# A change to a kernel

A Trainium2 kernel in raw Bass. Each change is traced through the code before it is run; then its result is given, and at the end why.

## The inputs

From the reference program:

~~~python
kernel_name = 'mk_xattn_ffn_d1_seqx_r2_bac3b0'
~~~

The reference program's inputs, by name, type and shape:

~~~text
x: float32 [8, 512, 512]
ctx_1024: float32 [8, 512, 512]
L0_xattn_W_proj: float32 [512, 512]
L0_xattn_b_proj: float32 [512]
L0_ffn_wf: float32 [512, 512]
L0_ffn_uf: float32 [512, 512]
L0_ffn_bf: float32 [512]
L0_ffn_wi: float32 [512, 512]
L0_ffn_ui: float32 [512, 512]
L0_ffn_bi: float32 [512]
L0_ffn_wc: float32 [512, 512]
L0_ffn_uc: float32 [512, 512]
L0_ffn_bc: float32 [512]
L0_ffn_wo: float32 [512, 512]
L0_ffn_uo: float32 [512, 512]
L0_ffn_bo: float32 [512]
L0_ffn_in_c: float32 [512]
~~~

## The kernel

This version passes the check below. Parts that the changes do not touch are left out, as marked.

~~~python
from contextlib import ExitStack
import concourse.bass as bass
from concourse import mybir
F32 = mybir.dt.float32
F32R = mybir.dt.float32r
ALU = mybir.AluOpType
ACT = mybir.ActivationFunctionType
AX = mybir.AxisListType
P = 128
HEAD = 32
HPG = P // HEAD
WINDOW = 64
KEYS = P + 2 * WINDOW
EPS = 1e-5
NEG = -3.0e38
DMA = 16
def bass_xattn_ffn(nc, x, ctx_rows, ctx_t, w_proj, b_proj, w_gates, u_gates, biases, w_out, u_out,
                   b_out, in_c, out, x1_dram, k_parts, q_parts):
    B, T, D = x.shape
    TT = T // P
    G = D // P
    SCALE = float(HEAD) ** -0.5
    NG = 3
    UNITS = NG * G
    SLOTS = G * TT
    NSTACK = DMA * P // HEAD
    KEY0 = [min(max(P * t - WINDOW, 0), T - KEYS) for t in range(TT)]
    VTILES = [[k // P + c if k % P == 0 else TT + k // P + c for c in range(2)] for k in KEY0]
    NV = 2 * TT - 1
    MASK0 = [WINDOW + KEY0[t] - (P * t - WINDOW) for t in range(TT)]
    MASKW = KEYS + 2 * WINDOW
    QUARTERS = UNITS * G
    HEADQ, SLOTQ = (4, 6, 2), 2
    steps = []
    q = 0
    def cells(n):
        nonlocal q
        for _ in range(n):
            if q < QUARTERS:
                steps.append(("cell", q))
                q += 1
    cells(HEADQ[0])
    steps.append(("norm1", 0))
    cells(HEADQ[1])
    steps.append(("prep", 0))
    cells(HEADQ[2])
    for s in range(SLOTS + 1):
        if s > 0:
            steps.append(("turn", s - 1))
        if s < SLOTS:
            steps.append(("score", s))
            if s % TT == 1 and s // TT + 1 < G:
                steps.append(("prep", s // TT + 1))
        else:
            steps.append(("weights", 0))
        cells(SLOTQ // 2)
# ... lines 57 to 62 left out
    steps.append(("state", 0))
    for t in range(TT):
        steps.append(("proj", t))
        if t > 0:
            steps.append(("turn2", t - 1))
    steps.append(("turn2", TT - 1))
    attn_kinds = ("norm1", "prep", "turn", "score", "value", "norm", "weights", "proj", "turn2")
    cell_kinds = ("cell", "state")
    chunks = [(g, u, k) for g in range(NG) for u in range(2) for k in range(G)]
    NCH = len(chunks)
    WPS = NCH // (SLOTS - TT)
    with ExitStack() as ctx:
        def sb(name, shape, dt):
            return ctx.enter_context(nc.sbuf_tensor(name, shape, dt))
        def pb(name):
            return ctx.enter_context(nc.psum_tensor(name, [P, 512], F32))
        def sem(name):
            return ctx.enter_context(nc.semaphore(name))
        gate_w = sb("gate_w", [P, NG, 2, 2, G, D], F32R)
        key_stack = sb("key_stack", [P, 2, HPG, T], F32R)
        query_stack = sb("query_stack", [P, HPG, T], F32R)
        x2t_hi = sb("x2t_hi", [P, G, T], F32R)
        x2t_lo = sb("x2t_lo", [P, G, T], F32R)
        xa = sb("xa", [P, G, T], F32)
        state = sb("state", [P, G, T], F32)
        state_hi = sb("state_hi", [P, G, T], F32R)
        state_lo = sb("state_lo", [P, G, T], F32R)
# ... lines 90 to 96 left out
        stage_lo = stage[:, 1, :]
        xr = sb("xr", [P, 2, D], F32)
        x2 = sb("x2", [P, D], F32)
        recip_sb = x2
        ident = sb("ident", [P, P], F32)
        rowsum = sb("rowsum", [P, TT, HPG], F32)
        recip = sb("recip", [P, TT, P], F32)
# ... lines 104 to 106 left out
        c0 = sb("c0", [P, G], F32)
# ... lines 108 to 113 left out
        mv2 = sb("mv2", [P, 2], F32)
        ve2 = sb("ve2", [P, 1], F32)
        rs2 = sb("rs2", [P, 1], F32)
# ... lines 117 to 119 left out
        ps_v = pb("ps_v")
        ps_x = pb("ps_x")
        ps_d = [pb("ps_d0"), pb("ps_d1")]
        ps_proj = ps_s + ps_t
        x_in = sem("x_in"); k_in = sem("k_in"); v_in = [sem("v_in0"), sem("v_in1")]
        k_out = sem("k_out"); q_out = sem("q_out"); k_stacked = sem("k_stacked"); q_stacked = [sem("q_stacked0"), sem("q_stacked1")]
        xr_in = [sem("xr_in0"), sem("xr_in1")]; x1_out = [sem("x1_out0"), sem("x1_out1")]
        w_in = [sem(f"w_in{i}") for i in range(G)]
# ... lines 128 to 133 left out
        x2_done = sem("x2_done"); x2_lo = sem("x2_lo"); w_lo = sem("w_lo")
        in_gate = sem("in_gate"); kept = sem("kept"); cell = sem("cell"); c_lo = sem("c_lo")
        bias_half = sem("bias_half"); c_init = sem("c_init")
        k_hi = sem("k_hi"); q_hi = sem("q_hi"); expd = sem("expd"); turned_a = sem("turned_a")
        recip_out = sem("recip_out"); x2_hi = sem("x2_hi"); w_hi = sem("w_hi")
        gated = sem("gated"); c_hi = sem("c_hi")
        q_turned = sem("q_turned"); scored = sem("scored"); turned = sem("turned")
        valued = sem("valued"); spread = sem("spread"); projected = sem("projected")
        x2_turned = sem("x2_turned"); gate_sum = sem("gate_sum")
        passed = sem("passed")
        e = {n: sem("e_" + n) for n in (
            "raw_in", "hi", "lo", "base_mm", "base", "stat", "aggr", "var", "rstd", "x2",
            "turned", "x2hi", "x2lo", "mm", "sum", "tanh", "out", "bo_in")}
        probs_w = probs[:, :, :, :].rearrange("p a h k -> p (a h k)").rearrange("p (k n) -> p k n", k=G)
        e_x_in = [sem(f"e_x_in{t}") for t in range(TT)]
        e_stored = [sem(f"e_stored{t}") for t in range(TT)]
        block = ctx.enter_context(nc.Block())
        def at(eng, s, per, b, k):
            if isinstance(b, int):
                if per * b + k > 0:
                    eng.wait_ge(s, per * b + k)
            else:
                eng.wait_ge(s, b * per + k)
                if eng is nc.sync:
                    unregistered(eng)
        def unregistered(eng):
            eng.sem_inc(passed, 1)
        def bodies(eng, body):
            body(0, attn_kinds, None)
            body(1, attn_kinds + cell_kinds, 0)
            with eng.Fori(2, B) as b:
                body(b, attn_kinds + cell_kinds, b - 1)
            body(B, cell_kinds, B - 1)
        @block.sync
        def _(sp):
            x_v = x.rearrange("b (t p) (g c) -> b t p g c", p=P, c=P)
            def load_x(b):
                at(sp, projected, TT, b, 0)
                for t in range(TT):
                    sp.dma_start(xa[:, :, t * P:(t + 1) * P], x_v[b, t]).then_inc(x_in, DMA)
            def stack(dst, parts, order, cols, s):
                src = parts.rearrange("(h d) s t -> s d h t", h=HPG)
                for r, part in enumerate(order):
                    sp.dma_start(dst[HEAD * r:HEAD * (r + 1), :, cols].bitcast(F32),
                                 src[part, :, :, cols]).then_inc(s, DMA)
            def body(b, kinds, _):
                first = isinstance(b, int) and b == 0
                for kind, n in steps:
                    if kind not in kinds:
                        continue
                    if kind == "norm1":
                        load_x(b)
                    if kind == "prep":
                        g = n
                        at(sp, q_out, DMA * G, b, DMA * g)
                        sp.dma_start(stage_lo, ctx_t[b, g * P:(g + 1) * P, :]).then_inc(k_in, DMA)
                        at(sp, valued, SLOTS, b, TT * (g - 1))
                        rows = ctx_rows[b].rearrange("(t p) c -> p t c", p=P)
                        sp.dma_start(values[:, g % 2, 0:TT, :],
                                     rows[:, :, g * P:(g + 1) * P]).then_inc(v_in[g % 2], DMA)
                        rows = ctx_rows[b, WINDOW:T - WINDOW, :].rearrange("(t p) c -> p t c", p=P)
                        sp.dma_start(values[:, g % 2, TT:NV, :],
                                     rows[:, :, g * P:(g + 1) * P]).then_inc(v_in[g % 2], DMA)
                        at(sp, k_lo, G, b, g + 1)
                        at(sp, k_stacked, NSTACK * G, b, NSTACK * g)
                        sp.dma_start(k_parts, stage[:, :, :]).then_inc(k_out, DMA)
                        at(sp, k_out, DMA * G, b, DMA * (g + 1))
                        at(sp, scored, 2 * SLOTS, b, 2 * TT * (g - 1))
                        stack(key_stack[:, g % 2], k_parts, (0, 1, 0, 1), slice(0, T), k_stacked)
                        at(sp, q_lo, G, b, g + 1)
                        for landed in q_stacked:
                            at(sp, landed, NSTACK * G, b, NSTACK * g)
                        sp.dma_start(q_parts, stage[:, :, :]).then_inc(q_out, DMA)
                        at(sp, q_out, DMA * G, b, DMA * (g + 1))
                        for half_ in range(2):
                            at(sp, scored, 2 * SLOTS, b, 2 * (TT * (g - 1) + TT // 2 * (half_ + 1)))
                            stack(query_stack, q_parts, (0, 0, 1, 1), slice(half_ * T // 2, (half_ + 1) * T // 2), q_stacked[half_])
                        if first and g == 0:
                            load_weights(0, G)
                    if kind == "value" and first and n >= TT:
                        s = n - TT
                        load_weights(WPS * s + G, min(WPS * (s + 1) + G, NCH))
                    if kind == "weights":
                        at(sp, turned, 2 * SLOTS, b, 2 * SLOTS)
                        sp.dma_start(probs_w, w_proj.rearrange("(k p) n -> p k n", p=P)).then_inc(proj_in, DMA)
                    if kind == "proj":
                        t = n
                        at(sp, x1_out[t % 2], DMA * TT // 2, b, DMA * (t // 2))
                        at(sp, x2_done, TT, b, t - 1)
                        sp.dma_start(xr[:, t % 2, :], x[b, t * P:(t + 1) * P, :]).then_inc(xr_in[t % 2], DMA)
            def load_weights(n0, n1):
                for n in range(n0, n1):
                    at(sp, w_lo, 0, 0, n - G + 1)
                    gt, u, k = chunks[n]
                    sp.dma_start(state[:, n % G, :], (u_gates if u else w_gates)[gt][k * P:(k + 1) * P, :])\
                      .then_inc(w_in[n % G], DMA)
            for gt in range(NG):
                sp.dma_start(bias[:, gt, :], biases[gt]).then_inc(const_in, DMA)
            sp.dma_start(c0[:, :], in_c).then_inc(const_in, DMA)
            sp.dma_start(bp_row[:, :], b_proj.partition_broadcast(P)).then_inc(bp_in, DMA)
# ... lines 234 to 241 left out
            def last(b):
                for t in range(TT):
                    if isinstance(b, int) and b == 0:
                        if t == 0:
                            sp.wait_ge(e["lo"], 2 * G)
                    else:
                        at(sp, e_stored[t], DMA, b, 0)
                    sp.dma_start(xa[:, t, :], x1_dram[b, t * P:(t + 1) * P, :]).then_inc(e_x_in[t], DMA)
                    if t >= 2:
                        store(b, t - 2)
                store(b, TT - 2)
                store(b, TT - 1)
            def store(b, t):
                at(sp, e["out"], TT, b, t + 1)
                sp.dma_start(out[b, t * P:(t + 1) * P, :], xa[:, t, :]).then_inc(e_stored[t], DMA)
            last(0)
            with sp.Fori(1, B) as b:
# ... lines 259 to 262 left out
        def _(pool):
            pool.memset(ident[:, :], 0.0).then_inc(consts, 1)
            pool.memset(mask[:, :], 0.0).then_inc(consts, 1)
            pool.memset(half[:, :], -0.5).then_inc(consts, 1)
# ... lines 267 to 273 left out
                               base=3 * WINDOW, pattern=[[-1, MASKW]], channel_multiplier=1).then_inc(consts, 1)
            pool.wait_ge(bp_in, DMA)
            def body(b, kinds, _):
                if "prep" not in kinds:
                    return
                at(pool, var1, 1, b, 1)
                pool.tensor_tensor(rs1[:, :], ve1[:, :], half[:, :], ALU.pow).then_inc(rstd1, 1)
                for t in range(TT):
                    at(pool, xr_in[t % 2], DMA * TT // 2, b, DMA * (t // 2 + 1))
                    pool.tensor_tensor(xr[:, t % 2, :], xr[:, t % 2, :], bp_row[:, :], ALU.add)\
                        .then_inc(xr_ready, 1)
                    at(pool, var2, TT, b, t + 1)
                    pool.tensor_tensor(rs2[:, :], ve2[:, :], half[:, 0:1], ALU.pow).then_inc(rstd2, 1)
                    at(pool, x1_done, TT, b, t + 1)
                    pool.dma_start(x1_dram[b, t * P:(t + 1) * P, :], xr[:, t % 2, :]).then_inc(x1_out[t % 2], DMA)
            bodies(pool, body)
            def last(b):
                for t in range(TT):
                    at(pool, e["var"], TT, b, t + 1)
                    pool.tensor_tensor(rs2[:, :], ve2[:, :], half[:, 0:1], ALU.pow).then_inc(e["rstd"], 1)
                    if t > 0:
                        total(b, t - 1)
                total(b, TT - 1)
            def total(b, t):
                at(pool, e["tanh"], TT, b, t + 1)
                pool.tensor_tensor(xa[:, t, :], xa[:, t, :], gate[:, t % 2, :], ALU.add).then_inc(e["out"], 1)
            last(0)
            with pool.Fori(1, B) as b:
                last(b)
        @block.tensor
        def _(pe):
            def product(ps, lhs, rhs, start, stop):
                pe.matmul(ps, lhs[0], rhs[0], start=start, stop=False)
                pe.matmul(ps, lhs[0], rhs[1], start=False, stop=False)
                return pe.matmul(ps, lhs[1], rhs[0], start=False, stop=stop)
            pe.wait_ge(consts, 4)
            def body(b, kinds, bc):
                first = isinstance(b, int) and b == 0
                for kind, n in steps:
                    if kind not in kinds:
                        continue
                    if kind == "prep":
                        g = n
                        if g == 0:
                            at(pe, ln1, TT, b, TT)
# ... lines 319 to 323 left out
                        for t in range(TT):
                            mm = pe.transpose(ps_x[:, t * P:(t + 1) * P], xa[:, g, t * P:(t + 1) * P], ident[:, :])
                        mm.then_inc(q_turned, 1)
                    elif kind == "score":
                        g, t = n // TT, n % TT
# ... lines 329 to 372 left out
                    elif kind == "norm":
# ... lines 374 to 379 left out
                        for t in range(TT):
                            mm = pe.transpose(ps_x[:, t * P:(t + 1) * P],
                                              recip[:, t, :],
                                              ident[:, :])
                        mm.then_inc(spread, 1)
                    elif kind == "proj":
                        t = n
# ... lines 387 to 392 left out
                        for k in range(G):
                            mm = pe.matmul(ps_proj[t][:, :], xa[:, k, t * P:(t + 1) * P], probs_w[:, k, :],
                                           start=(k == 0), stop=(k == G - 1))
                        mm.then_inc(projected, 1)
                    elif kind == "turn2":
                        t = n
# ... lines 399 to 401 left out
                        else:
                            at(pe, x2_lo, TT, b, t)
                        for k in range(G):
                            mm = pe.transpose(ps_x[:, k * P:(k + 1) * P], x2[:, k * P:(k + 1) * P], ident[:, :])
                        mm.then_inc(x2_turned, 1)
                    elif kind == "cell":
                        u, k = n // G, n % G
                        m, gt = u // NG, u % NG
                        if n == 0:
                            if isinstance(bc, int) and bc == 0:
                                pe.wait_ge(w_lo, NCH)
                            at(pe, x2_lo, TT, bc, TT)
                            at(pe, x2_hi, TT, bc, TT)
                            at(pe, c_hi, G, bc, G)
                            at(pe, c_lo, G, bc, G)
                        if k == 0:
                            at(pe, gated, UNITS, bc, max(u - 1, 0))
                        cols = slice(m * P, (m + 1) * P)
                        ps = ps_d[u % 2][:, :]
                        product(ps, (gate_w[:, gt, 0, 0, k, cols], gate_w[:, gt, 0, 1, k, cols]),
                                (x2t_hi[:, k, :], x2t_lo[:, k, :]), k == 0, False)
                        mm = product(ps, (gate_w[:, gt, 1, 0, k, cols], gate_w[:, gt, 1, 1, k, cols]),
                                     (state_hi[:, k, :], state_lo[:, k, :]), False, k == G - 1)
                        if k == G - 1:
                            mm.then_inc(gate_sum, 1)
            bodies(pe, body)
            pe.wait_ge(e["lo"], 2 * G)
            pe.wait_ge(e["hi"], 2 * G)
            at(pe, c_lo, G, B, G)
            for t in range(TT):
                for k in range(G):
                    mm = product(ps_proj[t][:, :], (state_hi[:, k, t * P:(t + 1) * P], state_lo[:, k, t * P:(t + 1) * P]),
                                 (gate_w[:, 0, 1, 0, k, :], gate_w[:, 0, 1, 1, k, :]), k == 0, k == G - 1)
                mm.then_inc(e["base_mm"], 1)
            def last(b):
                def turn(t):
                    at(pe, e["x2"], TT, b, t + 1)
                    at(pe, e["x2lo"], TT, b, t)
                    for k in range(G):
                        mm = pe.transpose(ps_x[:, k * P:(k + 1) * P], x2[:, k * P:(k + 1) * P], ident[:, :])
                    mm.then_inc(e["turned"], 1)
                def mms(t):
                    at(pe, e["x2lo"], TT, b, t + 1)
                    at(pe, e["x2hi"], TT, b, t + 1)
                    at(pe, e["sum"], TT, b, t - 1)
                    for k in range(G):
                        mm = product(ps_d[t % 2][:, :], (x2t_hi[:, k, t * P:(t + 1) * P], x2t_lo[:, k, t * P:(t + 1) * P]),
                                     (gate_w[:, 0, 0, 0, k, :], gate_w[:, 0, 0, 1, k, :]), k == 0, k == G - 1)
                    mm.then_inc(e["mm"], 1)
                turn(0)
                for t in range(TT):
# ... lines 453 to 459 left out
        def _(act):
            def split_weights(n0, n1):
                for n in range(n0, n1):
                    gt, u, k = chunks[n]
                    act.wait_ge(w_in[n % G], DMA * (n // G + 1))
                    act.activation(gate_w[:, gt, u, 0, k, :], state[:, n % G, :], ACT.Copy,
                                   scale=0.5 if u else 1.0).then_inc(w_hi, 1)
            def body(b, kinds, bc):
                first = isinstance(b, int) and b == 0
                for kind, n in steps:
                    if kind not in kinds:
                        continue
                    if kind == "prep":
                        g = n
                        at(act, k_in, DMA * G, b, DMA * (g + 1))
                        act.activation(stage_hi, stage_lo, ACT.Copy).then_inc(k_hi, 1)
                        at(act, q_turned, G, b, g + 1)
                        at(act, k_out, DMA * G, b, DMA * (g + 1))
                        act.activation(stage_hi, ps_x[:, :], ACT.Copy).then_inc(q_hi, 1)
                    elif kind == "score":
                        at(act, nmax, SLOTS, b, n + 1)
                        for h in range(HPG):
                            at(act, inv, SLOTS, b, n - TT + 1)
                            row = probs[:, n % 2, h, :]
                            act.activation(row, row, ACT.Exp, bias=negmax[:, n % 2, h:h + 1], scale=SCALE,
                                           accum_out=rowsum[:, n % TT, h:h + 1]).then_inc(expd, 1)
                    elif kind == "turn":
                        at(act, turned, 2 * SLOTS, b, 2 * n + 1)
                        at(act, valued, SLOTS, b, n)
                        act.activation(probs_t[:, 0:HPG, :], ps_t[0][:, :].rearrange("p (a q) -> p a q", a=HPG),
                                       ACT.Copy).then_inc(turned_a, 1)
                    elif kind == "norm":
                        at(act, spread, G, b, n + 1)
                        at(act, attn_t, G, b, n)
                        at(act, x2_turned, TT, b, 0)
                        act.activation(recip_sb[:, :], ps_x[:, :], ACT.Copy).then_inc(recip_out, 1)
                    elif kind == "turn2":
                        t = n
                        at(act, x2_turned, TT, b, t + 1)
                        if t == 0 and bc is not None:
                            at(act, gate_sum, UNITS, bc, UNITS)
                        act.activation(x2t_hi[:, :, t * P:(t + 1) * P],
                                       ps_x[:, :].rearrange("p (k q) -> p k q", k=G), ACT.Copy).then_inc(x2_hi, 1)
                    elif kind == "cell" and n % G == G - 1:
                        u = n // G
                        m, gt = u // NG, u % NG
                        at(act, gate_sum, UNITS, bc, u + 1)
                        if gt == 2:
                            at(act, in_gate, G, bc, m + 1)
                        else:
                            at(act, cell, G, bc, m)
                        act.activation(gate[:, min(gt, 1), :], ps_d[u % 2][:, :], ACT.Tanh, bias=bias[:, gt, m:m + 1],
                                       scale=1.0 if gt == 0 else 0.5).then_inc(gated, 1)
                    elif kind == "state":
                        for m in range(G):
                            at(act, cell, G, bc, m + 1)
                            at(act, gate_sum, UNITS, bc, UNITS)
                            act.activation(state_hi[:, m, :], state[:, m, :], ACT.Copy).then_inc(c_hi, 1)
                    if first and kind == "value" and n >= TT:
                        split_weights(WPS * (n - TT), WPS * (n - TT + 1))
                if first:
                    for m in range(G):
                        act.wait_ge(c_init, G + m + 1)
                        act.activation(state_hi[:, m, :], state[:, m, :], ACT.Copy).then_inc(c_hi, 1)
                    act.wait_ge(bias_half, 1)
            bodies(act, body)
            at(act, gate_sum, UNITS, B, 0)
            act.wait_ge(e["raw_in"], 2 * DMA)
            for k in range(G):
                act.activation(gate_w[:, 0, 0, 0, k, :], xa[:, k, :], ACT.Copy).then_inc(e["hi"], 1)
            for k in range(G):
                act.activation(gate_w[:, 0, 1, 0, k, :], probs_w[:, k, :], ACT.Copy, scale=0.5).then_inc(e["hi"], 1)
            def last(b):
                for t in range(TT):
                    at(act, e["turned"], TT, b, t + 1)
                    at(act, e["mm"], TT, b, t + 1 - TT)
                    act.activation(x2t_hi[:, :, t * P:(t + 1) * P],
                                   ps_x[:, :].rearrange("p (k q) -> p k q", k=G), ACT.Copy).then_inc(e["x2hi"], 1)
                    if t > 0:
                        tanh(b, t - 1)
                tanh(b, TT - 1)
            def tanh(b, t):
                at(act, e["sum"], TT, b, t + 1)
                act.activation(gate[:, t % 2, :], gate[:, t % 2, :], ACT.Tanh).then_inc(e["tanh"], 1)
# ... lines 544 to 547 left out
        def _(dve):
            dve.wait_ge(const_in, DMA * (NG + 1))
            dve.tensor_scalar(bias[:, 1:NG, :], bias[:, 1:NG, :], 0.5, None, ALU.mult).then_inc(bias_half, 1)
            dve.wait_ge(consts, 6)
            def split_weights(n0, n1):
                for n in range(n0, n1):
                    gt, u, k = chunks[n]
                    dve.wait_ge(w_hi, n + 1)
                    dve.scalar_tensor_tensor(out=gate_w[:, gt, u, 1, k, :], in0=state[:, n % G, :],
                                             scalar=0.5 if u else 1.0,
                                             in1=gate_w[:, gt, u, 0, k, :].bitcast(F32),
                                             op0=ALU.mult, op1=ALU.subtract).then_inc(w_lo, 1)
            def body(b, kinds, bc):
                first = isinstance(b, int) and b == 0
                def norm1():
                    for t in range(TT):
                        at(dve, x_in, DMA * TT, b, DMA * TT)
                        dve.bn_stats(st1[:, t, :], xa[:, :, t * P:(t + 1) * P]).then_inc(stat1, 1)
                    for t in range(TT):
                        at(dve, stat1, TT, b, t + 1)
                        unregistered(dve)
                        dve.bn_aggr(mv1[:, t, :], st1[:, t, :]).then_inc(aggr1, 1)
                    at(dve, aggr1, TT, b, TT)
                    dve.tensor_scalar(ve1[:, :], mv1[:, :, 1], EPS, None, ALU.add).then_inc(var1, 1)
                    at(dve, rstd1, 1, b, 1)
                    for t in range(TT):
                        tile = xa[:, :, t * P:(t + 1) * P]
                        dve.tensor_scalar(tile, tile, mv1[:, t, 0:1], rs1[:, t:t + 1], ALU.subtract, ALU.mult)\
                           .then_inc(ln1, 1)
                for kind, n in steps:
                    if kind not in kinds:
                        continue
                    if kind == "norm1":
                        norm1()
                    elif kind == "prep":
                        g = n
                        at(dve, k_hi, G, b, g + 1)
                        dve.tensor_tensor(stage_lo, stage_lo, stage[:, 0, :],
                                          ALU.subtract).then_inc(k_lo, 1)
                        at(dve, q_hi, G, b, g + 1)
                        dve.tensor_tensor(stage_lo, ps_x[:, :], stage[:, 0, :],
                                          ALU.subtract).then_inc(q_lo, 1)
                    elif kind == "score":
                        g, t = n // TT, n % TT
                        at(dve, turned, 2 * SLOTS, b, 2 * (n - 1))
                        for h in range(HPG):
# ... lines 594 to 596 left out
                            dve.tensor_tensor_reduce(probs[:, n % 2, h, :],
                                                     ps_s[h // 2][:, (h % 2) * KEYS:(h % 2 + 1) * KEYS],
                                                     mask[:, MASK0[t]:MASK0[t] + KEYS], 1.0, NEG,
                                                     ALU.add, ALU.max, rowmax[:, n % 2, h:h + 1]).then_inc(masked, 1)
                        at(dve, masked, HPG * SLOTS, b, HPG * (n + 1))
                        dve.tensor_scalar(negmax[:, n % 2, :], rowmax[:, n % 2, :], -SCALE, None, ALU.mult)\
                           .then_inc(nmax, 1)
                    elif kind == "turn":
                        at(dve, turned, 2 * SLOTS, b, 2 * n + 2)
                        at(dve, valued, SLOTS, b, n)
                        dve.tensor_copy(probs_t[:, HPG:2 * HPG, :], ps_t[1][:, :].rearrange("p (a q) -> p a q", a=HPG))\
                           .then_inc(turned_b, 1)
                        at(dve, spread, G, b, n // TT)
                        dve.reciprocal(rowsum[:, n % TT, :], rowsum[:, n % TT, :]).then_inc(inverted, 1)
                        at(dve, inverted, SLOTS, b, n + 1)
                        dve.tensor_copy(recip[:, n % TT, :].rearrange("p (h d) -> p h d", h=HPG),
                                        rowsum[:, n % TT, :].unsqueeze(2).to_broadcast([P, HPG, HEAD])).then_inc(inv, 1)
                    elif kind == "norm":
                        at(dve, recip_out, G, b, n + 1)
                        at(dve, valued, SLOTS, b, TT * (n + 1))
                        dve.tensor_tensor(xa[:, n, :], ps_v[:, :], recip_sb[:, :], ALU.mult).then_inc(attn_t, 1)
                    elif kind == "proj":
                        t = n
                        at(dve, projected, TT, b, t + 1)
                        at(dve, xr_ready, TT, b, t + 1)
                        row = xr[:, t % 2, :]
                        dve.tensor_tensor(row, ps_proj[t][:, :], row, ALU.add).then_inc(x1_done, 1)
                        norm2(b, t)
                    elif kind == "turn2":
                        t = n
                        at(dve, x2_hi, TT, b, t + 1)
                        dve.tensor_tensor(x2t_lo[:, :, t * P:(t + 1) * P],
                                          ps_x[:, :].rearrange("p (k q) -> p k q", k=G),
                                          x2t_hi[:, :, t * P:(t + 1) * P].bitcast(F32),
                                          ALU.subtract).then_inc(x2_lo, 1)
                    elif kind == "cell" and n % G == G - 1:
                        u = n // G
                        m, gt = u // NG, u % NG
                        at(dve, gated, UNITS, bc, u + 1)
                        if gt == 1:
                            dve.scalar_tensor_tensor(out=gate[:, 0, :], in0=gate[:, 1, :], scalar=1.0, in1=gate[:, 0, :],
                                                     op0=ALU.add, op1=ALU.mult).then_inc(in_gate, 1)
                        if gt == 2:
                            dve.scalar_tensor_tensor(out=gate[:, 1, :], in0=gate[:, 1, :], scalar=1.0, in1=state[:, m, :],
                                                     op0=ALU.add, op1=ALU.mult).then_inc(kept, 1)
                            at(dve, kept, G, bc, m + 1)
                            at(dve, in_gate, G, bc, m + 1)
                            dve.scalar_tensor_tensor(out=state[:, m, :], in0=gate[:, 1, :], scalar=0.5, in1=gate[:, 0, :],
                                                     op0=ALU.mult, op1=ALU.add).then_inc(cell, 1)
                    elif kind == "state":
                        for m in range(G):
                            at(dve, c_hi, G, bc, G + m + 1)
                            dve.tensor_tensor(state_lo[:, m, :], state[:, m, :], state_hi[:, m, :].bitcast(F32),
                                              ALU.subtract).then_inc(c_lo, 1)
                    if first and kind == "value" and n >= TT:
                        split_weights(WPS * (n - TT), WPS * (n - TT + 1))
                if first:
                    dve.wait_ge(w_lo, NCH)
                    for m in range(G):
                        dve.memset(state[:, m, :], 0.0).then_inc(c_init, 1)
                    dve.wait_ge(c_init, G)
                    for m in range(G):
                        dve.tensor_scalar(state[:, m, :], state[:, m, :], c0[:, m:m + 1], 2.0, ALU.add, ALU.mult)\
                           .then_inc(c_init, 1)
                    for m in range(G):
                        dve.wait_ge(c_hi, m + 1)
                        dve.tensor_tensor(state_lo[:, m, :], state[:, m, :], state_hi[:, m, :].bitcast(F32),
                                          ALU.subtract).then_inc(c_lo, 1)
            def norm2(b, t):
                row = xr[:, t % 2, :]
                at(dve, x1_done, TT, b, t + 1)
                dve.bn_stats(st2[:, :], row).then_inc(stat2, 1)
                at(dve, stat2, TT, b, t + 1)
                unregistered(dve)
                dve.bn_aggr(mv2[:, :], st2[:, :]).then_inc(aggr2, 1)
                at(dve, aggr2, TT, b, t + 1)
                dve.tensor_scalar(ve2[:, :], mv2[:, 1:2], EPS, None, ALU.add).then_inc(var2, 1)
                at(dve, rstd2, TT, b, t + 1)
                at(dve, x2_turned, TT, b, t)
                dve.tensor_scalar(x2[:, :], row, mv2[:, 0:1], rs2[:, 0:1], ALU.subtract, ALU.mult).then_inc(x2_done, 1)
            bodies(dve, body)
            for k in range(G):
                dve.wait_ge(e["hi"], k + 1)
                dve.tensor_tensor(gate_w[:, 0, 0, 1, k, :], xa[:, k, :], gate_w[:, 0, 0, 0, k, :].bitcast(F32),
                                  ALU.subtract).then_inc(e["lo"], 1)
            for k in range(G):
                dve.wait_ge(e["hi"], G + k + 1)
                dve.scalar_tensor_tensor(out=gate_w[:, 0, 1, 1, k, :], in0=probs_w[:, k, :], scalar=0.5,
                                         in1=gate_w[:, 0, 1, 0, k, :].bitcast(F32),
                                         op0=ALU.mult, op1=ALU.subtract).then_inc(e["lo"], 1)
            dve.wait_ge(e["bo_in"], DMA)
            for t in range(TT):
                dve.wait_ge(e["base_mm"], t + 1)
                dve.tensor_tensor(state[:, t, :], ps_proj[t][:, :], bp_row[:, :], ALU.add).then_inc(e["base"], 1)
            def last(b):
                def norm(t):
                    row = xa[:, t, :]
                    at(dve, e_x_in[t], DMA, b, DMA)
                    dve.bn_stats(st2[:, :], row).then_inc(e["stat"], 1)
                    at(dve, e["stat"], TT, b, t + 1)
                    unregistered(dve)
                    dve.bn_aggr(mv2[:, :], st2[:, :]).then_inc(e["aggr"], 1)
                    at(dve, e["aggr"], TT, b, t + 1)
                    dve.tensor_scalar(ve2[:, :], mv2[:, 1:2], EPS, None, ALU.add).then_inc(e["var"], 1)
                    at(dve, e["rstd"], TT, b, t + 1)
                    at(dve, e["turned"], TT, b, t)
                    dve.tensor_scalar(x2[:, :], row, mv2[:, 0:1], rs2[:, 0:1], ALU.subtract, ALU.mult)\
                       .then_inc(e["x2"], 1)
                def low(t):
                    at(dve, e["x2hi"], TT, b, t + 1)
                    dve.tensor_tensor(x2t_lo[:, :, t * P:(t + 1) * P],
                                      ps_x[:, :].rearrange("p (k q) -> p k q", k=G),
                                      x2t_hi[:, :, t * P:(t + 1) * P].bitcast(F32),
                                      ALU.subtract).then_inc(e["x2lo"], 1)
                def total(t):
                    at(dve, e["mm"], TT, b, t + 1)
                    at(dve, e["base"], 0, 0, TT)
                    at(dve, e["out"], TT, b, t - 1)
                    dve.tensor_tensor(gate[:, t % 2, :], ps_d[t % 2][:, :], state[:, t, :], ALU.add)\
                       .then_inc(e["sum"], 1)
# ... lines 717 to 725 left out
def kernel(x, ctx_1024, L0_xattn_W_proj, L0_xattn_b_proj, L0_ffn_wf, L0_ffn_uf, L0_ffn_bf, L0_ffn_wi,
# ... lines 727 to 730 left out
    def transposed(a):
        return np.ascontiguousarray(np.swapaxes(np.asarray(a), -1, -2))
    def columns(a):
        return np.ascontiguousarray(np.asarray(a).reshape(-1, P).T)
# ... lines 735 to 744 left out
    d = {n: nc.dram_tensor(n, a.shape, mybir.dt.from_np(a.dtype), kind="ExternalInput").ap()
         for n, a in arrays.items()}
    out = nc.dram_tensor("out", arrays["x"].shape, F32, kind="ExternalOutput").ap()
    x1_dram = nc.dram_tensor("x1_dram", arrays["x"].shape, F32, kind="Internal").ap()
    k_parts, q_parts = (nc.dram_tensor(n, (P, 2, arrays["x"].shape[1]), F32, kind="Internal").ap()
# ... lines 750 to 757 left out
~~~

## The check

Each version is built for the chip and then run in the instruction-level simulator with its race detector on. The run must end, and the outputs must be finite and agree with the reference within bounds. A version can fail by a data race, a semaphore race, a deadlock, NaN or inf, wrong values, a read of memory that it has not written, or a refusal by the build. The simulator fills memory that was never written with NaN and refuses most reads of bytes that still belong to an earlier tile.

## Change 1, to the kernel above

~~~diff
--- before.py
+++ after.py
@@ -29,28 +29,32 @@
     NV = 2 * TT - 1
     MASK0 = [WINDOW + KEY0[t] - (P * t - WINDOW) for t in range(TT)]
     MASKW = KEYS + 2 * WINDOW
-    QUARTERS = UNITS * G
-    HEADQ, SLOTQ = (4, 6, 2), 2
+    AHEAD = 2
+    HEADQ, SLOTQ = (7, 5), 2
     steps = []
+    quarters = [(u, h) for u in range(UNITS) for h in range(G) if u >= AHEAD or h >= G // 2]
+    QUARTERS = len(quarters)
     q = 0
     def cells(n):
         nonlocal q
         for _ in range(n):
             if q < QUARTERS:
-                steps.append(("cell", q))
+                steps.append(("cell", quarters[q]))
                 q += 1
+    steps.append(("norm1", 0))
+    steps.append(("keys", 0))
     cells(HEADQ[0])
-    steps.append(("norm1", 0))
+    steps.append(("queries", 0))
     cells(HEADQ[1])
-    steps.append(("prep", 0))
-    cells(HEADQ[2])
     for s in range(SLOTS + 1):
         if s > 0:
             steps.append(("turn", s - 1))
         if s < SLOTS:
             steps.append(("score", s))
+            if s % TT == 0 and s // TT + 1 < G:
+                steps.append(("keys", s // TT + 1))
             if s % TT == 1 and s // TT + 1 < G:
-                steps.append(("prep", s // TT + 1))
+                steps.append(("queries", s // TT + 1))
         else:
             steps.append(("weights", 0))
         cells(SLOTQ // 2)
@@ -63,10 +67,12 @@
     steps.append(("state", 0))
     for t in range(TT):
         steps.append(("proj", t))
-        if t > 0:
-            steps.append(("turn2", t - 1))
+        if t > 1:
+            steps.append(("turn2", t - 2))
+    steps.append(("turn2", TT - 2))
+    steps += [("ahead", u) for u in range(AHEAD)]
     steps.append(("turn2", TT - 1))
-    attn_kinds = ("norm1", "prep", "turn", "score", "value", "norm", "weights", "proj", "turn2")
+    attn_kinds = ("norm1", "keys", "queries", "ahead", "turn", "score", "value", "norm", "weights", "proj", "turn2")
     cell_kinds = ("cell", "state")
     chunks = [(g, u, k) for g in range(NG) for u in range(2) for k in range(G)]
     NCH = len(chunks)
@@ -97,7 +103,7 @@
         stage_lo = stage[:, 1, :]
         xr = sb("xr", [P, 2, D], F32)
         x2 = sb("x2", [P, D], F32)
-        recip_sb = x2
+        recip_sb = x2[:, :]
         ident = sb("ident", [P, P], F32)
         rowsum = sb("rowsum", [P, TT, HPG], F32)
         recip = sb("recip", [P, TT, P], F32)
@@ -121,7 +127,7 @@
         ps_x = pb("ps_x")
         ps_d = [pb("ps_d0"), pb("ps_d1")]
         ps_proj = ps_s + ps_t
-        x_in = sem("x_in"); k_in = sem("k_in"); v_in = [sem("v_in0"), sem("v_in1")]
+        x_in = [sem(f"x_in{t}") for t in range(TT)]; k_in = sem("k_in"); v_in = [sem("v_in0"), sem("v_in1")]
         k_out = sem("k_out"); q_out = sem("q_out"); k_stacked = sem("k_stacked"); q_stacked = [sem("q_stacked0"), sem("q_stacked1")]
         xr_in = [sem("xr_in0"), sem("xr_in1")]; x1_out = [sem("x1_out0"), sem("x1_out1")]
         w_in = [sem(f"w_in{i}") for i in range(G)]
@@ -144,6 +150,8 @@
         e = {n: sem("e_" + n) for n in (
             "raw_in", "hi", "lo", "base_mm", "base", "stat", "aggr", "var", "rstd", "x2",
             "turned", "x2hi", "x2lo", "mm", "sum", "tanh", "out", "bo_in")}
+        def x2_at(t):
+            return x2[:, :] if t % 2 == 0 else recip[:, :, :].rearrange("p t c -> p (t c)")
         probs_w = probs[:, :, :, :].rearrange("p a h k -> p (a h k)").rearrange("p (k n) -> p k n", k=G)
         e_x_in = [sem(f"e_x_in{t}") for t in range(TT)]
         e_stored = [sem(f"e_stored{t}") for t in range(TT)]
@@ -170,7 +178,7 @@
             def load_x(b):
                 at(sp, projected, TT, b, 0)
                 for t in range(TT):
-                    sp.dma_start(xa[:, :, t * P:(t + 1) * P], x_v[b, t]).then_inc(x_in, DMA)
+                    sp.dma_start(xa[:, :, t * P:(t + 1) * P], x_v[b, t]).then_inc(x_in[t], DMA)
             def stack(dst, parts, order, cols, s):
                 src = parts.rearrange("(h d) s t -> s d h t", h=HPG)
                 for r, part in enumerate(order):
@@ -183,7 +191,7 @@
                         continue
                     if kind == "norm1":
                         load_x(b)
-                    if kind == "prep":
+                    if kind == "keys":
                         g = n
                         at(sp, q_out, DMA * G, b, DMA * g)
                         sp.dma_start(stage_lo, ctx_t[b, g * P:(g + 1) * P, :]).then_inc(k_in, DMA)
@@ -200,6 +208,8 @@
                         at(sp, k_out, DMA * G, b, DMA * (g + 1))
                         at(sp, scored, 2 * SLOTS, b, 2 * TT * (g - 1))
                         stack(key_stack[:, g % 2], k_parts, (0, 1, 0, 1), slice(0, T), k_stacked)
+                    if kind == "queries":
+                        g = n
                         at(sp, q_lo, G, b, g + 1)
                         for landed in q_stacked:
                             at(sp, landed, NSTACK * G, b, NSTACK * g)
@@ -274,7 +284,7 @@
                                base=3 * WINDOW, pattern=[[-1, MASKW]], channel_multiplier=1).then_inc(consts, 1)
             pool.wait_ge(bp_in, DMA)
             def body(b, kinds, _):
-                if "prep" not in kinds:
+                if "proj" not in kinds:
                     return
                 at(pool, var1, 1, b, 1)
                 pool.tensor_tensor(rs1[:, :], ve1[:, :], half[:, :], ALU.pow).then_inc(rstd1, 1)
@@ -306,13 +316,22 @@
                 pe.matmul(ps, lhs[0], rhs[0], start=start, stop=False)
                 pe.matmul(ps, lhs[0], rhs[1], start=False, stop=False)
                 return pe.matmul(ps, lhs[1], rhs[0], start=False, stop=stop)
+            def quarter(u, h):
+                m, gt = u // NG, u % NG
+                is_u = h < G // 2
+                hi, lo = (state_hi, state_lo) if is_u else (x2t_hi, x2t_lo)
+                for k in range(G // 2 * (h % 2), G // 2 * (h % 2 + 1)):
+                    w = gate_w[:, gt, 1 if is_u else 0, :, k, m * P:(m + 1) * P]
+                    mm = product(ps_d[u % 2][:, :], (w[:, 0, :], w[:, 1, :]), (hi[:, k, :], lo[:, k, :]),
+                                 h == 0 and k == 0, h == G - 1 and k == G - 1)
+                return mm
             pe.wait_ge(consts, 4)
             def body(b, kinds, bc):
                 first = isinstance(b, int) and b == 0
                 for kind, n in steps:
                     if kind not in kinds:
                         continue
-                    if kind == "prep":
+                    if kind == "queries":
                         g = n
                         if g == 0:
                             at(pe, ln1, TT, b, TT)
@@ -402,27 +421,29 @@
                         else:
                             at(pe, x2_lo, TT, b, t)
                         for k in range(G):
-                            mm = pe.transpose(ps_x[:, k * P:(k + 1) * P], x2[:, k * P:(k + 1) * P], ident[:, :])
+                            mm = pe.transpose(ps_x[:, k * P:(k + 1) * P], x2_at(t)[:, k * P:(k + 1) * P],
+                                              ident[:, :])
                         mm.then_inc(x2_turned, 1)
+                    elif kind == "ahead":
+                        u = n
+                        if u == 0:
+                            if first:
+                                pe.wait_ge(w_lo, NCH)
+                            at(pe, c_hi, G, b, G)
+                            at(pe, c_lo, G, b, G)
+                        if u < 2:
+                            at(pe, gated, UNITS, b, 0)
+                        for h in range(G // 2):
+                            quarter(u, h)
                     elif kind == "cell":
-                        u, k = n // G, n % G
-                        m, gt = u // NG, u % NG
-                        if n == 0:
-                            if isinstance(bc, int) and bc == 0:
-                                pe.wait_ge(w_lo, NCH)
+                        u, h = n
+                        if n == quarters[0]:
                             at(pe, x2_lo, TT, bc, TT)
                             at(pe, x2_hi, TT, bc, TT)
-                            at(pe, c_hi, G, bc, G)
-                            at(pe, c_lo, G, bc, G)
-                        if k == 0:
-                            at(pe, gated, UNITS, bc, max(u - 1, 0))
-                        cols = slice(m * P, (m + 1) * P)
-                        ps = ps_d[u % 2][:, :]
-                        product(ps, (gate_w[:, gt, 0, 0, k, cols], gate_w[:, gt, 0, 1, k, cols]),
-                                (x2t_hi[:, k, :], x2t_lo[:, k, :]), k == 0, False)
-                        mm = product(ps, (gate_w[:, gt, 1, 0, k, cols], gate_w[:, gt, 1, 1, k, cols]),
-                                     (state_hi[:, k, :], state_lo[:, k, :]), False, k == G - 1)
-                        if k == G - 1:
+                        if h == 0:
+                            at(pe, gated, UNITS, bc, u - 1)
+                        mm = quarter(u, h)
+                        if h == G - 1:
                             mm.then_inc(gate_sum, 1)
             bodies(pe, body)
             pe.wait_ge(e["lo"], 2 * G)
@@ -469,10 +490,12 @@
                 for kind, n in steps:
                     if kind not in kinds:
                         continue
-                    if kind == "prep":
+                    if kind == "keys":
                         g = n
                         at(act, k_in, DMA * G, b, DMA * (g + 1))
                         act.activation(stage_hi, stage_lo, ACT.Copy).then_inc(k_hi, 1)
+                    elif kind == "queries":
+                        g = n
                         at(act, q_turned, G, b, g + 1)
                         at(act, k_out, DMA * G, b, DMA * (g + 1))
                         act.activation(stage_hi, ps_x[:, :], ACT.Copy).then_inc(q_hi, 1)
@@ -492,7 +515,7 @@
                         at(act, spread, G, b, n + 1)
                         at(act, attn_t, G, b, n)
                         at(act, x2_turned, TT, b, 0)
-                        act.activation(recip_sb[:, :], ps_x[:, :], ACT.Copy).then_inc(recip_out, 1)
+                        act.activation(recip_sb, ps_x[:, :], ACT.Copy).then_inc(recip_out, 1)
                     elif kind == "turn2":
                         t = n
                         at(act, x2_turned, TT, b, t + 1)
@@ -500,8 +523,8 @@
                             at(act, gate_sum, UNITS, bc, UNITS)
                         act.activation(x2t_hi[:, :, t * P:(t + 1) * P],
                                        ps_x[:, :].rearrange("p (k q) -> p k q", k=G), ACT.Copy).then_inc(x2_hi, 1)
-                    elif kind == "cell" and n % G == G - 1:
-                        u = n // G
+                    elif kind == "cell" and n[1] == G - 1:
+                        u = n[0]
                         m, gt = u // NG, u % NG
                         at(act, gate_sum, UNITS, bc, u + 1)
                         if gt == 2:
@@ -561,7 +584,7 @@
                 first = isinstance(b, int) and b == 0
                 def norm1():
                     for t in range(TT):
-                        at(dve, x_in, DMA * TT, b, DMA * TT)
+                        at(dve, x_in[t], DMA, b, DMA)
                         dve.bn_stats(st1[:, t, :], xa[:, :, t * P:(t + 1) * P]).then_inc(stat1, 1)
                     for t in range(TT):
                         at(dve, stat1, TT, b, t + 1)
@@ -579,11 +602,13 @@
                         continue
                     if kind == "norm1":
                         norm1()
-                    elif kind == "prep":
+                    elif kind == "keys":
                         g = n
                         at(dve, k_hi, G, b, g + 1)
                         dve.tensor_tensor(stage_lo, stage_lo, stage[:, 0, :],
                                           ALU.subtract).then_inc(k_lo, 1)
+                    elif kind == "queries":
+                        g = n
                         at(dve, q_hi, G, b, g + 1)
                         dve.tensor_tensor(stage_lo, ps_x[:, :], stage[:, 0, :],
                                           ALU.subtract).then_inc(q_lo, 1)
@@ -607,6 +632,7 @@
                         dve.tensor_copy(probs_t[:, HPG:2 * HPG, :], ps_t[1][:, :].rearrange("p (a q) -> p a q", a=HPG))\
                            .then_inc(turned_b, 1)
                         at(dve, spread, G, b, n // TT)
+                        at(dve, x2_turned, TT, b, 0)
                         dve.reciprocal(rowsum[:, n % TT, :], rowsum[:, n % TT, :]).then_inc(inverted, 1)
                         at(dve, inverted, SLOTS, b, n + 1)
                         dve.tensor_copy(recip[:, n % TT, :].rearrange("p (h d) -> p h d", h=HPG),
@@ -614,7 +640,7 @@
                     elif kind == "norm":
                         at(dve, recip_out, G, b, n + 1)
                         at(dve, valued, SLOTS, b, TT * (n + 1))
-                        dve.tensor_tensor(xa[:, n, :], ps_v[:, :], recip_sb[:, :], ALU.mult).then_inc(attn_t, 1)
+                        dve.tensor_tensor(xa[:, n, :], ps_v[:, :], recip_sb, ALU.mult).then_inc(attn_t, 1)
                     elif kind == "proj":
                         t = n
                         at(dve, projected, TT, b, t + 1)
@@ -629,8 +655,8 @@
                                           ps_x[:, :].rearrange("p (k q) -> p k q", k=G),
                                           x2t_hi[:, :, t * P:(t + 1) * P].bitcast(F32),
                                           ALU.subtract).then_inc(x2_lo, 1)
-                    elif kind == "cell" and n % G == G - 1:
-                        u = n // G
+                    elif kind == "cell" and n[1] == G - 1:
+                        u = n[0]
                         m, gt = u // NG, u % NG
                         at(dve, gated, UNITS, bc, u + 1)
                         if gt == 1:
@@ -672,8 +698,8 @@
                 at(dve, aggr2, TT, b, t + 1)
                 dve.tensor_scalar(ve2[:, :], mv2[:, 1:2], EPS, None, ALU.add).then_inc(var2, 1)
                 at(dve, rstd2, TT, b, t + 1)
-                at(dve, x2_turned, TT, b, t)
-                dve.tensor_scalar(x2[:, :], row, mv2[:, 0:1], rs2[:, 0:1], ALU.subtract, ALU.mult).then_inc(x2_done, 1)
+                at(dve, x2_turned, TT, b, t - 1)
+                dve.tensor_scalar(x2_at(t), row, mv2[:, 0:1], rs2[:, 0:1], ALU.subtract, ALU.mult).then_inc(x2_done, 1)
             bodies(dve, body)
             for k in range(G):
                 dve.wait_ge(e["hi"], k + 1)
~~~

### Trace

1. Hunks in order, without judgement.
   - Steps: `quarters` replaces counted cells, `AHEAD = 2`, `HEADQ = (7, 5)`. `norm1` moves to the front and `prep` splits into `keys` and `queries`.
   - Tail: `turn2` is delayed by two, and `ahead` 0 and 1 go between `turn2` TT-2 and TT-1. `attn_kinds` gains the new kinds.
   - Names: `recip_sb` becomes an AP, `x_in` becomes TT semaphores, `x2_at(t)` alternates `x2` and `recip`.
   - Sync: `x_in[t]`, and `prep` split in two.
   - Pool: the guard tests "proj".
   - PE: `quarter`, `queries`, the transpose of `x2_at(t)`, a new `ahead` with the waits on `c_hi` and `c_lo`, a rewritten `cell` on `ps_d` and `gated`.
   - ACT: `keys`/`queries`, the `recip_sb` operand, the cell index.
   - DVE: `x_in[t]`, `keys`/`queries`, a new `x2_turned` wait in `turn`, the cell index, and `norm2` writing `x2_at(t)` after `x2_turned` t-1.

2. Sizes. `ps_x` is 512 columns and takes TT transposes of 128 as well as G of them, so G = TT = 4 fits the code. UNITS = 12. `quarters` holds 48 - 4 = 44 entries: units 0 and 1 keep only h = 2, 3. The lines that place later cells are partly left out.

3. `x_in[t]`. Each body's load adds 16 to each of four semaphores. DVE waits `at(dve, x_in[t], DMA, b, DMA)`, which is 16 for b = 0 and 32 for b = 1. One DMA per body feeds each count, and `load_x` waits `projected` for 4·b before refilling `xa`. The counts close.

4. `keys`/`queries` and `stage`. Could ACT overwrite `stage_hi` while the key parts are still being stored? ACT waits `at(act, k_out, DMA * G, b, DMA * (g + 1))` before the query copy. DVE's query write to `stage_lo` waits `q_hi`, which follows that copy. The next `ctx_t` load waits `q_out` for 16·g. SP still issues keys before queries. This closes.

5. `x2_at`. `norm2(b, 1)` writes `recip`. Its last readers are PE's `spread` transposes; DVE `norm` waits `recip_out`, whose ACT instruction waited `spread`, so that write is ordered. For t = 2, `x2` is rewritten after `x2_turned` 4b+1, meaning turn2 0 has been read; t = 3 waits 4b+2, meaning turn2 1 has been read. In the next body `recip` is first rewritten in `turn`, where `at(dve, x2_turned, TT, b, 0)` now stands. The wait at the head of PE's `turn2` is partly left out (lines 399 to 401). Nothing fails in the printed lines.

6. `quarter`. h = 0, 1 use `state_hi`/`state_lo` with weight index 1; h = 2, 3 use `x2t` with index 0. k runs 0-1 or 2-3. `start` is true only at h = 0, k = 0, and `stop` at h = 3, k = 3. Units 0 and 1 leave open groups in `ps_d0` and `ps_d1`, separate banks. The Trainium skill says a `first_mm` matmul clears bits only in its own bank and quadrants, so neither group damages the other. Unit 2 at h = 0 waits `gated` for 12·bc + 1, after ACT has read bank 0.

7. `ahead` in body 0. PE meets the kinds in step order: `turn2` 2, `ahead` 0, `ahead` 1, `turn2` 3. At `ahead` 0 with b = 0 it runs `pe.wait_ge(w_lo, NCH)`, then `at(pe, c_hi, G, b, G)`, i.e. `c_hi` >= 4, then `c_lo` >= 4. Who raises these before PE reaches `turn2` 3?
   - `w_lo`: DVE's `split_weights` runs inside the loop at `value` steps, WPS·(SLOTS - TT) = 2·12 = 24 = NCH increments. That wait can be met.
   - `c_hi`: ACT increments it in `state`, which is in `cell_kinds` and not in body 0, and in `if first: for m in range(G): act.wait_ge(c_init, G + m + 1)`. That `if first:` stands at the indentation of `for kind, n in steps:`, so it follows the whole step loop, including `turn2` 3.
   - `c_lo`: in DVE's `if first:` block, likewise after the loop; the `c_init` increments are there too.

8. Could ACT reach its tail block regardless? ACT's `turn2` 3 waits `at(act, x2_turned, TT, b, t + 1)`, i.e. `x2_turned` >= 4 at b = 0. `x2_turned` is raised only by PE's `turn2` steps: t = 0, 1, 2 give 3, and the fourth increment lies behind `ahead` in PE's program. An engine does not pass its own blocked wait, so ACT stays there and never writes the initial `state_hi`.

9. Could DVE break it? DVE's `turn2` 3 waits `x2_hi` >= 4, whose fourth increment is the ACT copy just shown to be blocked. DVE therefore never reaches `dve.memset(state[:, m, :], 0.0)` or the `c_init` increments, and even ACT's tail would lack them. No printed hunk moves either `if first:` block.

10. The cycle in numbers: PE holds at `c_hi` >= 4 with `c_hi` = 0; ACT holds at `x2_turned` >= 4 with 3; DVE holds at `x2_hi` >= 4 with 3. In the old code the `c_hi` wait stood in `cell` at n == 0 with bc = 0, run in `body(1, ...)`, by which time ACT and DVE had left body 0. Moving it ahead of body 0's last transpose closes the loop.

11. Later bodies, briefly. For b = 1, `c_hi` >= 8 is met by the initial 4 plus the `state` step of bc = 0, which stands before the `proj` steps. So only body 0 is stuck, but it runs first and on every schedule.

12. Weighing. The buffers and counts checked in steps 3 to 6 close on printed lines. The wait cycle among PE, ACT and DVE at the end of body 0 does not depend on timing and needs no left-out line. The forecast is a hang in the first batch, before any output is written.

Verdict before the run: it deadlocks (chance of passing: 3 in 100).

### Result

The version deadlocked.

~~~text
DeadlockException: Deadlock detected!
simulate(): machine quiescent with 25 timeline(s) still parked — deadlock:
  core 0 I-1509: parked on SemWait { wait: SyncWait { sync_type: semaphore, id: 160, ant_name: Some("c_hi"), wait_mode: sem_ge_imm, wait_value: Some(4), wait_reg: None }, receive_overhead_ns: 12 }
  core 0 I-232: parked on SemWait { wait: SyncWait { sync_type: semaphore, id: 131, ant_name: Some("k_lo"), wait_mode: sem_ge_imm, wait_value: Some(5), wait_reg: None }, receive_overhead_ns: 0 }
  core 0 I-4329: parked on SemWait { wait: SyncWait { sync_type: semaphore, id: 167, ant_name: Some("x2_turned"), wait_mode: sem_ge_imm, wait_value: Some(4), wait_reg: None }, receive_overhead_ns: 8 }
  core 0 I-5609: parked on SemWait { wait: SyncWait { sync_type: semaphore, id: 157, ant_name: Some("x2_hi"), wait_mode: sem_ge_imm, wait_value: Some(4), wait_reg: None }, receive_overhead_ns: 7 }
[cut]
~~~

## Trying a fix

Steps 7 to 10 found it: I-1509 is PE at `c_hi` >= 4, I-4329 ACT at `x2_turned` >= 4, I-5609 DVE at `x2_hi` >= 4; the message is cut. Initialising the state at `ahead` 0 on ACT and DVE keeps PE's new order.

~~~diff
--- before.py
+++ after.py
@@ -541,8 +541,9 @@
                     if first and kind == "value" and n >= TT:
                         split_weights(WPS * (n - TT), WPS * (n - TT + 1))
+                    if first and kind == "ahead" and n == 0:
+                        for m in range(G):
+                            act.wait_ge(c_init, G + m + 1)
+                            act.activation(state_hi[:, m, :], state[:, m, :], ACT.Copy).then_inc(c_hi, 1)
                 if first:
-                    for m in range(G):
-                        act.wait_ge(c_init, G + m + 1)
-                        act.activation(state_hi[:, m, :], state[:, m, :], ACT.Copy).then_inc(c_hi, 1)
                     act.wait_ge(bias_half, 1)
             bodies(act, body)
@@ -677,16 +678,16 @@
                     if first and kind == "value" and n >= TT:
                         split_weights(WPS * (n - TT), WPS * (n - TT + 1))
-                if first:
-                    dve.wait_ge(w_lo, NCH)
-                    for m in range(G):
-                        dve.memset(state[:, m, :], 0.0).then_inc(c_init, 1)
-                    dve.wait_ge(c_init, G)
-                    for m in range(G):
-                        dve.tensor_scalar(state[:, m, :], state[:, m, :], c0[:, m:m + 1], 2.0, ALU.add, ALU.mult)\
-                           .then_inc(c_init, 1)
-                    for m in range(G):
-                        dve.wait_ge(c_hi, m + 1)
-                        dve.tensor_tensor(state_lo[:, m, :], state[:, m, :], state_hi[:, m, :].bitcast(F32),
-                                          ALU.subtract).then_inc(c_lo, 1)
+                    if first and kind == "ahead" and n == 0:
+                        dve.wait_ge(w_lo, NCH)
+                        for m in range(G):
+                            dve.memset(state[:, m, :], 0.0).then_inc(c_init, 1)
+                        dve.wait_ge(c_init, G)
+                        for m in range(G):
+                            dve.tensor_scalar(state[:, m, :], state[:, m, :], c0[:, m:m + 1], 2.0, ALU.add, ALU.mult)\
+                               .then_inc(c_init, 1)
+                        for m in range(G):
+                            dve.wait_ge(c_hi, m + 1)
+                            dve.tensor_tensor(state_lo[:, m, :], state[:, m, :], state_hi[:, m, :].bitcast(F32),
+                                              ALU.subtract).then_inc(c_lo, 1)
             def norm2(b, t):
                 row = xr[:, t % 2, :]
~~~

ACT and DVE reach `ahead` 0 after `turn2` 2, which PE has already served, and all 24 `w_lo` increments come from earlier `value` steps. `c_hi` and `c_lo` therefore reach 4 without `turn2` 3, and every total stays as it was. The remaining risk is a race or wrong sum in body 1 or later, which the hang hid; the printed counts for `gated`, `recip` and `x2` close, so a pass is likely. Chance of passing: 85 in 100.

The patched version passed the check.

The pass confirms that the cycle was the hang and that the whole check holds with it gone; the patched version was not run on a chip. The patch cures the fault and keeps `ahead` before the last `turn2`. It gives up the old freedom of ACT and DVE to serve `turn2` 3 before the initial state. The two moved blocks were run only together, so neither is proven alone.

## Why change 1 failed

The deciding rule is that an engine stays at its own unmet wait, and what its program issues after that wait does not run. It shows in the result, where each engine of the cycle is parked. Before the change PE asked for the initial state only in `body(1, ...)`, after it had issued every transpose of body 0.

A chip would hang too (not run); the Trainium skill's page on debugging hangs names unsatisfiable semaphore waits as a cause.

The trace in hindsight. The forecast of a deadlock was right. Steps 7 to 9 and the counts of step 10 decided it, and they hold.

Step 10's "had left body 0" is wrong: in the old code PE could begin that wait while ACT and DVE were still in body 0, and what counted was that PE had already issued its last transpose. Recounted: 3·2·4 = 24 chunks, 48 - 4 = 44 quarters, and `x2_turned` reaches 3.

Step 5 rested in part on left-out lines at the head of PE's `turn2`, and step 2 on left-out lines that place later cells. The 24 `w_lo` increments of step 7 and of the try rest on left-out lines that place the `value` steps. The result bears them out, since PE is parked at `c_hi`, which it reaches only after `pe.wait_ge(w_lo, NCH)` is met. The patched version keeps the printed buffer changes of steps 3 to 6, so its pass clears them in the simulator only. The trace named no second fault, and the run of the patched version showed none.

To carry over. When a wait moves earlier in an engine's program, as here from a later body into an earlier one, check where each engine's program raises the semaphores it waits for, including one-time initial blocks after the loop, and whether reaching them needs, directly or through other engines, anything that the waiting engine issues after its wait.
